# A change to a kernel

A Trainium2 kernel in raw Bass. Each change is traced through the code before it is run; then its result is given, and at the end why.

## The inputs

The reference program's inputs, by name, type and shape:

~~~text
x: float32 [2, 1024, 256]
ctx_1024: float32 [2, 154, 256]
mask_BxSxS2_fk1: float32 [2, 1024, 154]
mask_BxS_ff1: float32 [2, 1024]
mask_BxS2_ik0: int32 [2, 154]
g_xattn: float32 [2]
g_ffn: float32 [2]
L0_xattn_Wq: float32 [256, 256]
L0_xattn_bq: float32 [256]
L0_xattn_Wk: float32 [256, 256]
L0_xattn_bk: float32 [256]
L0_xattn_Wv: float32 [256, 256]
L0_xattn_bv: float32 [256]
L0_xattn_Wo: float32 [256, 256]
L0_xattn_bo: float32 [256]
L0_ffn_W_up: float32 [1024, 256]
L0_ffn_W_down: float32 [256, 1024]
L0_ffn_W_q: float32 [512, 256]
L0_ffn_keys: float32 [4, 64, 2, 64]
L0_ffn_down_embed: float32 [1024, 256]
L0_ffn_up_embed: float32 [1024, 256]
L1_xattn_Ws: float32 [256, 256]
L1_xattn_W: float32 [256, 256]
L1_xattn_w: float32 [256, 1]
L1_xattn_b: float32 [1, 256]
L1_xattn_Wcw: float32 [1, 256]
L1_xattn_bcw: float32 [1]
L1_xattn_Wcb: float32 [1, 256]
L1_xattn_bcb: float32 [1]
L1_ffn_router_w: float32 [8, 256]
L1_ffn_w1: float32 [8, 1024, 256]
L1_ffn_b1: float32 [8, 1024]
L1_ffn_w2: float32 [8, 256, 1024]
L1_ffn_b2: float32 [8, 256]
~~~

## The kernel

This version passes the check below. Parts that the changes do not touch are left out, as marked.

~~~python
from contextlib import ExitStack
import numpy as np
import concourse.bass as bass
from concourse import mybir
ALU = mybir.AluOpType
ACT = mybir.ActivationFunctionType
F32 = mybir.dt.float32
BF16 = mybir.dt.bfloat16
I32 = mybir.dt.int32
U32 = mybir.dt.uint32
AX = mybir.AxisListType
P = 128
B, S, D = 2, 1024, 256
M = 154
NT = B * S // P
NTB = S // P
DC = D // P
H, HD = 16, 16
HG = P // HD
MT = M - P
TQ = 4
FF = 1024
FC = FF // P
PH, NK = 4, 64
NE = 1024
NX = NE // NK
MASKED = -(2.0 ** 100)
FAR = 3.0e38
EPS = 1e-5
NTU = 4
UN = NTU * P
UNITS = NT // NTU
IT, TI = 4, 39
TR = 10
RI = 4 * TR
R = IT * RI
RING = 13
E = 8
PLACES = B * S
PLACE_TILES = PLACES // P
GROUPS = [(0, 8, 0), (8, 4, 1), (12, 4, 1)]
NG = 8
STAGES = [9, 17, 2 * B * S // P + E - 1]
MOE_TILES = STAGES[-1]
LAST_TILES = STAGES[2] - STAGES[1]
REGION = E * PLACES + P
META = D
RW = D + 8
SLOTS = 8
VW = 32
NEG = -1e30
def build(nc, t, out):
    ctx = ExitStack()
    with ctx:
        WORDS = 53200
        arena = ctx.enter_context(nc.sbuf_tensor("arena", [P, WORDS], F32))
        top = [0]
        def words(n, at=None):
            o = top[0] if at is None else at
            if at is None:
                top[0] += n
            assert o + n <= WORDS, (o, n)
            return arena[:, o:o + n]
        def sem(name):
            return ctx.enter_context(nc.semaphore(name))
# ... lines 66 to 85 left out
        before = words(P)
# ... lines 87 to 89 left out
        bias_up = words(E * FC)
# ... lines 91 to 115 left out
        front0 = top[0]
# ... lines 117 to 188 left out
        gap0 = front0 + 2 * DC * FF
        hid_t = [words(FF, gap0 + k * FF) for k in range(2)]
        bias_y = words(E * D, gap0 + 2 * FF)
        rows_w = [words(GROUPS[g][1] * RW, gap0 + 2 * FF + E * D + at * RW).rearrange("p (i d) -> p i d", i=GROUPS[g][1])
                  for g, at in ((0, 0), (1, NG), (2, 0))]
        move0 = gap0 + 2 * FF + E * D + (NG + NTU) * RW
        row_in = [words(RW, move0 + k * RW) for k in range(2)]
        row_out = [words(D, move0 + 2 * RW + k * D) for k in range(2)]
        row_t = words(D, move0 + 2 * RW + 2 * D)
        assert move0 + 2 * RW + 3 * D <= front0 + E * DC * FF
        rho_back = [words(2 * UN, feat0 + u * DC * UN).rearrange("p (k n) -> p k n", k=2) for u in range(UNITS)]
        zero_rows = rho_rows[:, 0:RW]
        assert NT * M + DC * B * M <= PH * NE
        mask = big2[:, 0:NT * M]
        ctx_t = big2[:, NT * M:NT * M + DC * B * M].rearrange("p (c m) -> p c m", c=DC)
        stage = words(4 * S, ring0).rearrange("p (k n) -> p k n", k=4)
        wk = stage[:, 0, 0:512].rearrange("p (c n) -> p c n", c=DC)
        wv = stage[:, 0, 512:1024].rearrange("p (c n) -> p c n", c=DC)
        w_txt = stage[:, 1, 0:512].rearrange("p (c n) -> p c n", c=DC)
# ... lines 208 to 212 left out
        rho_d = nc.dram_tensor("rho_d", (UNITS, R, UN), F32, kind="Internal").ap()
        rows_d = nc.dram_tensor("rows_d", (REGION, RW), F32, kind="Internal").ap()
        sum_d = out
        pa = ctx.enter_context(nc.psum_tensor("pa", [P, 4, 512], F32))
        pf = ctx.enter_context(nc.psum_tensor("pf", [P, 3, 512], F32))
        pr = ctx.enter_context(nc.psum_tensor("pr", [P, 512], F32))[:, :]
        pa_flat = pa[:, :, :].rearrange("p k n -> p (k n)")
        gate_acc = [pf[:, 2, :], pr]
        hid_acc = pa_flat[:, 0:FF]
# ... lines 222 to 318 left out
        x_kept = [sem(f"x_kept_{g}") for g in range(len(GROUPS))]
        y_added = sem("y_added")
        scattered = [sem(f"scattered_{g}") for g in range(len(GROUPS))]
        row_landed = [sem(f"row_landed_{k}") for k in range(2)]
        bias_y_in = sem("bias_y_in")
        row_turned = sem("row_turned")
        row_t_ready = sem("row_t_ready")
        hid_made = sem("hid_made")
        hid_ready = sem("hid_ready")
        y_made = sem("y_made")
        y_ready = sem("y_ready")
        y_stored = [sem(f"y_stored_{k}") for k in range(2)]
        stored = sem("stored")
        CONSTS = 8
        TABLES = 11
        A_STEPS = 4
        F_STEPS = 20
        N_STEPS = 2
        G_STEPS = 1
        ORDER = [(r, c, j) for r in range(TR) for c in range(DC) for j in range(4) if 4 * r + j < TI]
        ROUND = len(ORDER)
        HALF = R // 2
        ROUND_AT = [0, 4, 8]
        KEEP_AT = 13
        FUSED = [(4, 1, 0, 0, 0, 0), (5, 1, 0, 1, 0, 1), (6, 2, 0, 2, 1, 1), (8, 4, 1, 0, 1, 1), (12, 1, 2, 0, 1, 1),
                 (13, 1, 2, 1, 1, None), (14, 1, 2, 2, None, None), (15, 1, 2, 3, None, None)]
        block = ctx.enter_context(nc.Block())
        @block.sync
        def _(sp):
            small = [(ctx_t, t["ctx_t"]), (w_txt, t["w_txt"]), (wk, t["wk_t"]), (wv, t["wv_t"]), (b_txt, t["b_txt"]),
                     (bk, t["bk"]), (ident, t["ident"]), (even_odd, t["even_odd"])]
            assert len(small) == CONSTS
            for dst, src in small:
# ... lines 352 to 372 left out
            sp.dma_start(rows_d.rearrange("(i p) d -> p i d", p=P),
                         zero_rows.unsqueeze(1).broadcast_to([P, REGION // P, RW])).then_inc(zeroed, 16)
            def rho_round(u, it):
                sp.wait_ge(rho_ready, it + u * IT + 2)
                for j in range(4):
                    sp.dma_start(rho_d[u, bass.ds(it * RI + j * TR, TR), :], rho_rows[32 * j:32 * j + TR, :]).then_inc(rho_out, 16)
            def rho_load(u):
                sp.wait_ge(rho_out, 64 * IT * (u + 1) + 64)
# ... lines 381 to 386 left out
            for e in range(E):
                sp.dma_start(w2[:, e * FC * D:(e + 1) * FC * D], t["w2"][:, e * FC * D:(e + 1) * FC * D]).then_inc(experts_in, 16)
            sp.dma_start(bias_y, t["bias_y"].partition_broadcast(P)).then_inc(bias_y_in, 16)
            def keep_x(g):
                i0, n, b = GROUPS[g]
                sp.wait_ge(var4_ready, g + 1)
                sp.dma_start(sum_d[i0 * P:(i0 + n) * P, :].rearrange("(i p) d -> p i d", p=P), x[:, i0:i0 + n, :]).then_inc(x_kept[g], 16)
# ... lines 394 to 396 left out
            owner_i = owner[0:1, :].bitcast(I32)
            def load_w1(m):
                if m in (0, *STAGES):
                    sp.wait_ge(tiles_ready, 1 + sum(m >= hi for hi in STAGES))
                e = sp.value_load(owner_i[:, m:m + 1], min_val=0, max_val=E - 1)
                sp.dma_start(w1[m % 2], t["w1"][bass.ds(e, 1), :, :].rearrange("e p n -> (e p) n")).then_inc(w1_in[m % 2], 16)
            def load_rows(m):
                if m in (0, *STAGES):
                    g = sum(m >= hi for hi in STAGES)
                    sp.wait_ge(tiles_ready, 1 + g)
                    sp.wait_ge(scattered[g], 32 * GROUPS[g][1])
                at = bass.ds(sp.value_load(tile_at_i[:, m:m + 1], min_val=0, max_val=REGION // P - 1) * P, P)
                sp.dma_start(row_in[m % 2], rows_d[at, :]).then_inc(row_landed[m % 2], 16)
            def expert_tile(m):
                if m + 3 < MOE_TILES:
                    sp.wait_ge(hid_made, m * 2 + 4)
                    load_w1(m + 3)
                if m == KEEP_AT:
                    keep_x(2)
                if m + 4 < MOE_TILES:
                    sp.wait_ge(row_turned, m + 3)
                    sp.wait_ge(row_t_ready, m + 3)
                    load_rows(m + 4)
            load_w1(0)
            load_w1(1)
            load_rows(0)
            load_rows(1)
            keep_x(1)
            sp.wait_ge(row_turned, 1)
            sp.wait_ge(row_t_ready, 1)
            load_rows(2)
            sp.wait_ge(hid_made, 2)
            load_w1(2)
            sp.wait_ge(row_turned, 2)
            sp.wait_ge(row_t_ready, 2)
            load_rows(3)
            for m in range(MOE_TILES):
                expert_tile(m)
                if m in ROUND_AT:
                    rho_round(UNITS - 1, ROUND_AT.index(m) + 1)
                    if m == ROUND_AT[-1]:
                        rho_load(UNITS - 1)
            for k in range(2):
                sp.wait_ge(y_stored[k], 16 * ((MOE_TILES + 1 - k) // 2))
        @block.gpsimd
        def _(pool):
            pool.memset(v_main[:, :, :, :], 0.0)
# ... lines 444 to 493 left out
            def rstd_rows(g):
                n = GROUPS[g][1]
                pool.wait_ge(var4_ready, g + 1)
                nc.gpsimd.tensor_tensor(rstd4[:, 0:n], var4[:, 0:n], neg_half[:, 0:n], ALU.pow).then_inc(rstd4_ready, 1)
            def scatter_rows(g):
                i0, n, b = GROUPS[g]
                pool.wait_ge(slots_ready, g + 1)
                for m in range(n):
                    for k in range(2):
                        at = k * NT + i0 + m
                        pool.indirect_dma_start(out=rows_d, out_offset=bass.IndirectOffsetOnAxis(ap=slots[:, at:at + 1].bitcast(U32), axis=0),
                                                in_=rows_w[g][:, m, :], in_offset=None).then_inc(scattered[g], 16)
            def add_rows(m):
                pool.wait_ge(y_ready, m + 1)
                if m in (0, *STAGES):
                    pool.wait_ge(x_kept[sum(m >= hi for hi in STAGES)], 16)
                if m > 0:
                    pool.wait_ge(y_stored[(m - 1) % 2], 16 * ((m + 1) // 2))
                token = row_token[:, m % SLOTS:m % SLOTS + 1].bitcast(U32)
                pool.indirect_dma_start(out=sum_d, out_offset=bass.IndirectOffsetOnAxis(ap=token, axis=0),
                                        in_=row_out[m % 2], in_offset=None, compute_op=ALU.add, bounds_check=B * S - 1, oob_is_err=False).then_inc(y_stored[m % 2], 16)
            rstd_rows(0)
            scatter_rows(0)
            rstd_rows(1)
            add_rows(0)
            add_rows(1)
            scatter_rows(1)
            for m in range(2, 13):
                add_rows(m)
            rstd_rows(2)
            for m in range(13, 16):
                add_rows(m)
            scatter_rows(2)
            for m in range(16, MOE_TILES):
                add_rows(m)
        @block.scalar
        def _(act):
            tables = [(gate[:, 0:4], t["gates"].partition_broadcast(P)), (bv, t["bv"].partition_broadcast(P)),
                      (gate_w, t["gate_w"]), (bq, t["bq"]), (bo, t["bo"].partition_broadcast(P)),
                      (q_mask, t["q_mask"].partition_broadcast(P)), (w_rho, t["w_rho"]),
                      (gate_bias, t["gate_bias"].partition_broadcast(P)), (w_router, t["w_router"]),
                      (before, t["before"]), (bias_up, t["bias_up"])]
            assert len(tables) == TABLES
            for dst, src in tables:
                act.dma_start(dst, src).then_inc(tables_in, 16)
            act.wait_ge(tables_in, 16 * TABLES)
            nc.scalar.activation(gate[:, 4:8], gate[:, 0:4], ACT.Tanh).then_inc(gates_on, 1)
            def att_exp(i, g):
                act.wait_ge(shifted, i * 2 + g + 1)
                p = prob[:, g, :]
                nc.scalar.activation(p, p, ACT.Exp, scale=0.25).then_inc(exp_done, 1)
            def ffn_up(i):
                act.wait_ge(up_made, i + 1)
                nc.scalar.activation(up_act, pf_flat[:, 0:FF], ACT.Tanh, scale=0.5).then_inc(up_tanh, 1)
            def ffn_up_silu(i):
                act.wait_ge(up_made, i + 1)
                nc.scalar.activation(up_t, pf_flat[:, 0:FF], ACT.Silu).then_inc(up_ready, 1)
            def ffn_last_silu(i):
                act.wait_ge(u_ready, i * 3 + 1)
                nc.scalar.activation(grid_rep, grid_b, ACT.Silu).then_inc(u_tanh, 1)
            def ffn_u_silu(i, g):
                act.wait_ge(u_ready, i * 3 + g + 2)
                h = slice(g * 2 * NE, (g + 1) * 2 * NE)
                nc.scalar.activation(big1[:, h], big1[:, h], ACT.Silu).then_inc(u_tanh, 1)
            def ffn_exp(i):
                act.wait_ge(e_in_ready, i + 1)
                nc.scalar.activation(e_in[:, :, :], e_in[:, :, :], ACT.Exp).then_inc(e_done, 1)
            def ffn_last(i):
                act.wait_ge(u_ready, i * 3 + 1)
                nc.scalar.activation(grid_rep, grid_b, ACT.Tanh, scale=0.5).then_inc(u_tanh, 1)
            def ffn_u(i, g):
                act.wait_ge(u_ready, i * 3 + g + 2)
                if g == 0:
                    act.wait_ge(down_made, i + 1)
                h = slice(g * 2 * NE, (g + 1) * 2 * NE)
                nc.scalar.activation(big2[:, h], big1[:, h], ACT.Tanh, scale=0.5).then_inc(u_tanh, 1)
            def att_prob_t(i, k):
                act.wait_ge(prob_turned, i * 5 + k + 1)
                rows = TQ * MT if k == 0 else P
                if k >= 3:
                    act.wait_ge(pv_done, i * 4 + k - 2)
                slot = 0 if k == 0 else 1 + k % 2
                nc.scalar.copy(prob_t[0:rows, slot, :], pa[0:rows, k % 2, :]).then_inc(prob_t_ready, 1)
            def att_o(i):
                act.wait_ge(pv_done, i * 4 + 4)
                nc.scalar.copy(o_t[:, :, :].rearrange("p q n -> p (q n)"), pa[:, 2, :]).then_inc(o_ready, 1)
            def ffn_w_t(i, k):
                act.wait_ge(w_turned, i * 2 + k + 1)
                nc.scalar.copy(big2[:, 512 * k:512 * k + 512], pf[:, 0, :]).then_inc(w_t_ready, 1)
            def ffn_pq(i):
                act.wait_ge(pq_made, i + 1)
                nc.scalar.copy(pq_t, pa[:, 3, :]).then_inc(pq_ready, 1)
            def tanh_rows(u, it, k0, k1):
                for k in range(k0, k1):
                    r, c, j = ORDER[k]
                    act.wait_ge(h_used, (it + u * IT) * ROUND + k + 1)
                    tt = it * TI + (u * NTU // NTB * M + 4 * r + j)
                    col = txt_bias[:, c, tt:tt + 1] if isinstance(tt, int) else txt_bias[:, c, bass.ds(tt, 1)]
                    nc.scalar.activation(ring[:, k % RING, :], feat_t[:, u, c, :], ACT.Tanh, bias=col).then_inc(h_ready, 1)
            def front_plain(i):
                j, l = i + 1, i + 2
# ... lines 595 to 637 left out
            with act.Fori(0, NTU) as i:
                front_plain(i)
            act.wait_ge(setup_read, 1)
            act.wait_ge(v_rest_in, 16 * TQ * B)
            for i0, n, u, it0, b2, b3 in FUSED:
                act.wait_ge(feat_done, (u + 1) * NTU)
                with act.Fori(0, n) as k:
                    front_tanh(k + i0, (u, k + it0), b2 is not None)
            act.wait_ge(feat_done, NT)
            def attend_exp(g):
                act.wait_ge(att1_in, g + 1)
                r = rho_t[:, 0:GROUPS[g][1] * R]
                nc.scalar.activation(r, r, ACT.Exp).then_inc(att1_exp, 1)
            def attend_gates(g):
                act.wait_ge(gates_in, g + 1)
                r = gates3[:, 0:2 * GROUPS[g][1]]
                nc.scalar.activation(r, r, ACT.Tanh).then_inc(gates_tanh, 1)
            def picks_exp_of(g):
                act.wait_ge(picks_in, g + 1)
                r = pick_p[:, GROUPS[g][0] * E:(GROUPS[g][0] + GROUPS[g][1]) * E]
                nc.scalar.activation(r, r, ACT.Exp).then_inc(picks_exp, 1)
            owner_i = owner[0:1, :].bitcast(I32)
            def gelu(m):
                if m in (0, *STAGES):
                    act.wait_ge(tiles_ready, 1 + sum(m >= hi for hi in STAGES))
                e = act.value_load(owner_i[:, m:m + 1], min_val=0, max_val=E - 1)
                for f in range(FC):
                    if f % 4 == 0:
                        act.wait_ge(hid_made, m * 2 + f // 4 + 1)
                    n = slice(f * P, (f + 1) * P)
                    v = nc.scalar.activation(hid_t[m % 2][:, n], hid_acc[:, n], ACT.Gelu_apprx_tanh,
                                             bias=bias_up[:, bass.ds(e * FC + f, 1)])
                    if f % 4 == 3:
                        v.then_inc(hid_ready, 1)
            L = UNITS - 1
            tanh_rows(L, 0, 0, 10)
            attend_exp(0)
            tanh_rows(L, 0, 10, 24)
            attend_gates(0)
            tanh_rows(L, 0, 24, 62)
            picks_exp_of(0)
            tanh_rows(L, 0, 62, ROUND)
            tanh_rows(L, 1, 0, 10)
            attend_exp(1)
            tanh_rows(L, 1, 10, 22)
            attend_gates(1)
            tanh_rows(L, 1, 22, 40)
            gelu(0)
            tanh_rows(L, 1, 40, 56)
            picks_exp_of(1)
            gelu(1)
            tanh_rows(L, 1, 56, 72)
            gelu(2)
            tanh_rows(L, 1, 72, ROUND)
            for it in range(2, IT):
                tanh_rows(L, it, 0, 12)
                for k in range(4):
                    gelu(4 * it - 5 + k)
                    tanh_rows(L, it, 18 * k + 12, min(18 * k + 30, ROUND))
            gelu(11)
            attend_exp(2)
            gelu(12)
            attend_gates(2)
            for m in range(13, 17):
                gelu(m)
            picks_exp_of(2)
            for m in range(17, MOE_TILES):
                gelu(m)
        @block.vector
        def _(dve):
            steps = [0]
            def link(ins):
                steps[0] += 1
                ins.then_inc(setup_step, 1)
                dve.wait_ge(setup_step, steps[0])
            dve.sem_inc(rho_ready, 1)
# ... lines 714 to 775 left out
            nc.vector.memset(carrier, 0.0).then_inc(setup_read, 1)
            def att_link(i, n, ins, plain=False):
                ins.then_inc(a_step, 1)
                dve.wait_ge(a_step, i * A_STEPS + n)
                if plain:
                    nc.vector.memset(carrier, 0.0)
            def ffn_link(i, n, ins, plain=False):
                ins.then_inc(f_step, 1)
                dve.wait_ge(f_step, i * F_STEPS + n)
                if plain:
                    nc.vector.memset(carrier, 0.0)
            def first_link(i, n, ins, plain=False):
                ins.then_inc(g_step, 1)
                dve.wait_ge(g_step, i * G_STEPS + n)
                if plain:
                    nc.vector.memset(carrier, 0.0)
            def norm_link(i, n, ins, plain=False):
                ins.then_inc(n_step, 1)
                dve.wait_ge(n_step, i * N_STEPS + n)
                if plain:
# ... lines 796 to 980 left out
            def rho_round(u, it):
                n = it + u * IT
                dve.wait_ge(h_used, (n + 1) * ROUND + RING)
                dve.wait_ge(rho_out, n * 64 + 64)
                nc.vector.tensor_copy(rho_rows, pr).then_inc(rho_ready, 1)
# ... lines 986 to 1139 left out
            def attend_scores(g):
                i0, n, b = GROUPS[g]
                rt = rho_t[:, 0:n * R]
                dve.wait_ge(rho_turned, g + 1)
                late_link(nc.vector.tensor_tensor(rt.rearrange("p (k i n) -> p k i n", k=n // 2, i=2),
                                                  pa[:, 4 - n // 2:4, 0:2 * R].rearrange("p k (i n) -> p k i n", i=2),
                                                  q_bias[:, b, :].unsqueeze(1).unsqueeze(1).broadcast_to([P, n // 2, 2, R]), ALU.add))
                rt = rt.rearrange("p (i n) -> p i n", i=n)
                late_link(nc.vector.tensor_reduce(mx[:, 0:n], rt, AX.X, ALU.max))
                nc.vector.tensor_tensor(rt, rt, mx[:, 0:n].unsqueeze(2).broadcast_to([P, n, R]), ALU.subtract).then_inc(att1_in, 1)
            def attend_dots(g):
                i0, n, b = GROUPS[g]
                rt = rho_t[:, 0:n * R].rearrange("p (i n) -> p i n", i=n)
                rw = rho_w[:, 0:n * R].rearrange("p (i n) -> p i n", i=n)
                dot = dots[:, 2 * NG:2 * NG + 2 * n].rearrange("p (k i) -> p k i", k=2)
                g3 = gates3[:, 0:2 * n].rearrange("p (k i) -> p k i", k=2)
                dve.wait_ge(att1_exp, g + 1)
                nc.vector.tensor_reduce(den[:, 0:n], rt, AX.X, ALU.add)
                for k in range(2):
                    late_link(nc.vector.tensor_tensor(rw, rt, gate_rows[:, k, b, :].unsqueeze(1).broadcast_to([P, n, R]), ALU.mult))
                    late_link(nc.vector.tensor_reduce(dot[:, k, :], rw, AX.X, ALU.add))
                late_link(nc.vector.reciprocal(den[:, 0:n], den[:, 0:n]))
                late_link(nc.vector.tensor_tensor(g3, dot, den[:, 0:n].unsqueeze(1).broadcast_to([P, 2, n]), ALU.mult))
                nc.vector.tensor_tensor(g3, g3, gate_bias.unsqueeze(2).broadcast_to([P, 2, n]), ALU.add).then_inc(gates_in, 1)
            def post(g):
                i0, n, b = GROUPS[g]
                own, gw, gb, shift = gates3[:, 0:2 * n], gates3[:, 0:n], gates3[:, n:2 * n], gates3[:, 2 * NG:2 * NG + n]
                dve.wait_ge(gates_tanh, g + 1)
                late_link(nc.vector.tensor_scalar(own, own, gate[:, 5:6], None, ALU.mult))
                late_link(nc.vector.tensor_tensor(gw, gw, rstd3[:, i0:i0 + n], ALU.mult))
                late_link(nc.vector.tensor_tensor(shift, gw, mean3[:, i0:i0 + n], ALU.mult))
                nc.vector.tensor_scalar(gw, gw, 1.0, None, ALU.add)
                late_link(nc.vector.tensor_tensor(gb, gb, shift, ALU.subtract))
                for m in range(n):
                    v = nc.vector.tensor_scalar(x[:, i0 + m, :], x[:, i0 + m, :], gw[:, m:m + 1], gb[:, m:m + 1], ALU.mult, ALU.add)
                late_link(v)
                for m in range(n):
                    v = nc.vector.bn_stats(bn4[:, 6 * m:6 * m + 6], x[:, i0 + m, :])
                late_link(v)
                for m in range(n):
                    v = nc.vector.bn_aggr(stat4[:, 2 * m:2 * m + 2], bn4[:, 6 * m:6 * m + 6])
                late_link(v)
                s4 = stat4[:, 0:2 * n].rearrange("p (m k) -> p m k", k=2)
                nc.vector.tensor_scalar(var4[:, 0:n].unsqueeze(2), s4[:, :, 1:2], EPS, None, ALU.add).then_inc(var4_ready, 1)
            def post_rows(g):
                i0, n, b = GROUPS[g]
                dve.wait_ge(rstd4_ready, g + 1)
                if g == 2:
                    dve.wait_ge(scattered[0], 32 * GROUPS[0][1])
                for m in range(n):
                    nc.vector.tensor_scalar(rows_w[g][:, m, 0:D], x[:, i0 + m, :], stat4[:, 2 * m:2 * m + 1], rstd4[:, m:m + 1],
                                            ALU.subtract, ALU.mult).then_inc(rows4_ready, 1)
            def post_rows_t(g):
                i0, n, b = GROUPS[g]
                for k in range(n // 2):
                    dve.wait_ge(rows4_turned, i0 // 2 + k + 1)
                    nc.vector.tensor_copy(rows_t[:, 2 * k:2 * k + 2, :].rearrange("p i n -> p (i n)"), pa[:, 4 - n // 2 + k, :]).then_inc(rows4_t_ready, 1)
            def route_parts(g):
                n = GROUPS[g][1]
                return [route[:, k * NG * E:k * NG * E + n * E] for k in range(8)], [
                    route[:, k * NG * E:k * NG * E + n * E].rearrange("p (i e) -> p i e", i=n) for k in range(8)]
            def route_picks(g):
                i0, n, b = GROUPS[g]
                part, v3 = route_parts(g)
# ... lines 1204 to 1223 left out
                nc.vector.tensor_tensor(picked, part[2], part[3], ALU.add).then_inc(pick_ready, 1)
            def route_gates(g):
                i0, n, b = GROUPS[g]
                part, v3 = route_parts(g)
                p3 = pick_p[:, i0 * E:(i0 + n) * E].rearrange("p (i e) -> p i e", i=n)
                d0, d1 = dots[:, 0:n], dots[:, NG:NG + n]
                pk = picks[:, 0:2 * n].rearrange("p (i k) -> p i k", k=2)
                nc.vector.tensor_copy(rows_w[g][:, :, META:META + 1], token_no[:, i0:i0 + n].unsqueeze(2))
                nc.vector.tensor_copy(rows_w[g][:, :, META + 1:META + 3], v3[1][:, :, 0:2])
                dve.wait_ge(picks_exp, g + 1)
                late_link(nc.vector.tensor_reduce(d0, p3, AX.X, ALU.add))
                late_link(nc.vector.reciprocal(d0, d0))
                late_link(nc.vector.tensor_tensor(pk, p3[:, :, 0:2], d0.unsqueeze(2).broadcast_to([P, n, 2]), ALU.mult))
                late_link(nc.vector.tensor_reduce(d1, pk, AX.X, ALU.add))
                late_link(nc.vector.tensor_scalar(d1, d1, 1e-8, None, ALU.add))
                late_link(nc.vector.reciprocal(d1, d1))
                late_link(nc.vector.tensor_tensor(pk, pk, d1.unsqueeze(2).broadcast_to([P, n, 2]), ALU.mult))
                nc.vector.tensor_scalar(rows_w[g][:, :, META + 3:META + 5], pk, gate[:, 7:8], None, ALU.mult)
            def route_places(g):
                i0, n, b = GROUPS[g]
                part, v3 = route_parts(g)
                place, total, first, mine = v3[4], v3[6], v3[7], v3[0]
                dve.wait_ge(ranks_made, g + 1)
                nc.vector.tensor_copy(part[4], pa[:, 3, 0:n * E])
                nc.vector.tensor_copy(first[:, 0, :], count)
                late_link(nc.vector.tensor_copy(part[6], pa[:, 3, n * E:2 * n * E]))
                for m in range(1, n):
                    late_link(nc.vector.tensor_tensor(first[:, m, :], first[:, m - 1, :], total[:, m - 1, :], ALU.add))
                nc.vector.tensor_tensor(count, first[:, n - 1, :], total[:, n - 1, :], ALU.add)
                late_link(nc.vector.tensor_tensor(place, place, first, ALU.add))
                late_link(nc.vector.tensor_tensor(place, place, place0.unsqueeze(1).broadcast_to([P, n, E]), ALU.add))
                for k in range(2):
                    d0 = dots[:, 2 * NG + k * n:2 * NG + k * n + n]
                    late_link(nc.vector.tensor_tensor(mine, v3[2 + k], place, ALU.mult))
                    late_link(nc.vector.tensor_reduce(d0, mine, AX.X, ALU.add))
                    v = nc.vector.tensor_copy(slots[:, k * NT + i0:k * NT + i0 + n].bitcast(I32), d0)
                v.then_inc(slots_ready, 1)
            def lay_tiles(s):
                lo, hi = (0, *STAGES)[s], STAGES[s]
                n, final = hi - lo, hi == MOE_TILES
# ... lines 1264 to 1296 left out
            owner_i = owner[0:1, :].bitcast(I32)
            def take_rows(m):
                row = row_in[m % 2]
                slot = slice(m % SLOTS, m % SLOTS + 1)
                dve.wait_ge(row_turned, m + 1)
                nc.vector.tensor_scalar(row_token[:, slot].bitcast(I32), row[:, META:META + 1], float(B * S), None, ALU.add)
                nc.vector.scalar_tensor_tensor(row_match, row[:, META + 1:META + 3], owner_f[:, m:m + 1], row[:, META + 3:META + 5],
                                               ALU.is_equal, ALU.mult, accum_out=row_gate[:, slot])
                nc.vector.tensor_copy(row_t, pf[:, 0, 0:D]).then_inc(row_t_ready, 1)
            def take_y(m):
                par = m % 2
                slot = slice(m % SLOTS, m % SLOTS + 1)
                if m in (0, *STAGES):
                    dve.wait_ge(tiles_ready, 1 + sum(m >= hi for hi in STAGES))
                e = dve.value_load(owner_i[:, m:m + 1], min_val=0, max_val=E - 1)
                dve.wait_ge(y_made, m + 1)
                if m >= 2:
                    dve.wait_ge(y_stored[par], m // 2 * 16)
                nc.vector.tensor_tensor(row_out[par], y_acc[par], bias_y[:, bass.ds(e * D, D)], ALU.add).then_inc(y_added, 1)
                dve.wait_ge(y_added, m + 1)
                nc.vector.tensor_scalar(row_out[par], row_out[par], row_gate[:, slot], None, ALU.mult).then_inc(y_ready, 1)
            L = UNITS - 1
            attend_scores(0)
            attend_dots(0)
            post(0)
            post_rows(0)
            post_rows_t(0)
            route_picks(0)
            route_gates(0)
            route_places(0)
            lay_tiles(0)
            rho_round(L, 0)
            attend_scores(1)
            attend_dots(1)
            post(1)
            dve.wait_ge(bias_y_in, 16)
            dve.wait_ge(tiles_ready, 1)
            take_rows(0)
            take_rows(1)
            post_rows(1)
            post_rows_t(1)
            take_rows(2)
            take_y(0)
            route_picks(1)
            route_gates(1)
            take_rows(3)
            take_y(1)
            route_places(1)
            lay_tiles(1)
            take_rows(4)
            rho_round(L, 1)
            take_y(2)
            for m in range(3, 7):
                take_rows(m + 2)
                take_y(m)
            rho_round(L, 2)
            for m in range(7, 11):
                take_rows(m + 2)
                take_y(m)
            rho_round(L, 3)
            m = 11
            take_rows(m + 2)
            take_y(m)
            attend_scores(2)
            take_rows(m + 3)
            attend_dots(2)
            take_y(m + 1)
            take_rows(m + 4)
            post(2)
            take_y(m + 2)
            take_rows(m + 5)
            post_rows(2)
            take_y(m + 3)
            post_rows_t(2)
            route_picks(2)
            route_gates(2)
            take_y(m + 4)
            route_places(2)
            lay_tiles(2)
            take_y(m + 5)
            take_rows(m + 6)
            take_rows(m + 7)
            for m in range(STAGES[1], MOE_TILES):
                if m + 2 < MOE_TILES:
                    take_rows(m + 2)
                take_y(m)
        @block.tensor
        def _(pe):
            mm = nc.tensor.matmul
            turn = nc.tensor.transpose
            pe.sem_inc(h_used, RING)
# ... lines 1388 to 1526 left out
            def tanh_rows(u, it, k0, k1):
                n0 = (it + u * IT) * ROUND
                for k in range(k0, k1, 4):
                    m = min(4, ROUND - k)
                    if k == 0:
                        pe.wait_ge(rho_ready, it + u * IT + 1)
                    pe.wait_ge(h_ready, n0 + k + m)
                    for kk in range(k, k + m):
                        r, c, j = ORDER[kk]
                        last = c == DC - 1 and 4 * (r + 1) + j >= TI
                        v = mm(pr[32 * j:32 * j + 32, :], window[:, c, 31 - r:63 - r], ring[:, kk % RING, :],
                               start=r == 0 and c == 0, stop=last)
                    v.then_inc(h_used, m)
# ... lines 1540 to 1669 left out
            for i0, n, u, it0, b2, b3 in FUSED:
                with pe.Fori(0, n) as k:
                    front_tanh(k + i0 if i0 < NT - 1 else i0, b2, b3, (u, k + it0))
            def rho_turn(g):
                i0, n, b = GROUPS[g]
                for u in range(i0 // NTU, (i0 + n) // NTU):
                    pe.wait_ge(rho_in[u], 16)
                if g == 0:
                    pe.wait_ge(feat_done, NT)
                else:
                    pe.wait_ge(slots_ready, g)
                for m in range(n):
                    u, c = (i0 + m) // NTU, (i0 + m) % NTU
                    for k in range(2):
                        at = (m % 2) * R + k * HALF
                        v = turn(pa[:, 4 - n // 2 + m // 2, at:at + HALF], rho_back[u][0:HALF, k, c * P:(c + 1) * P], ident[0:HALF, 0:HALF])
                v.then_inc(rho_turned, 1)
            def rows4_turn(g):
                i0, n, b = GROUPS[g]
                for k in range(n // 2):
                    pe.wait_ge(rows4_ready, i0 + 2 * k + 2)
                    for m in range(2 * k, 2 * k + 2):
                        for c in range(DC):
                            v = turn(pa[:, 4 - n // 2 + k, ((m % 2) * DC + c) * P:((m % 2) * DC + c + 1) * P],
                                     rows_w[g][:, m, c * P:(c + 1) * P], ident)
                    v.then_inc(rows4_turned, 1)
            def router(g):
                i0, n, b = GROUPS[g]
                pe.wait_ge(rows4_t_ready, (i0 + n) // 2)
                for m in range(n):
                    for c in range(DC):
                        v = mm(pa[:, 2, m * E:(m + 1) * E], rows_t[:, m, c * P:(c + 1) * P], w_router[:, c, :], start=c == 0, stop=c == 1)
                v.then_inc(router_made, 1)
            def ranks(g):
                T = GROUPS[g][1] * E
                picked = route[:, 5 * NG * E:5 * NG * E + T]
                pe.wait_ge(pick_ready, g + 1)
                mm(pa[:, 3, 0:T], before, picked, start=True, stop=True)
                mm(pa[:, 3, T:2 * T], ones, picked, start=True, stop=True).then_inc(ranks_made, 1)
            owner_i = owner[0:1, :].bitcast(I32)
            def turn_rows(m):
                pe.wait_ge(row_landed[m % 2], m // 2 * 16 + 16)
                for c in range(DC):
                    v = turn(pf[:, 0, c * P:(c + 1) * P], row_in[m % 2][:, c * P:(c + 1) * P], ident)
                v.then_inc(row_turned, 1)
            def up(m):
                pe.wait_ge(row_t_ready, m + 1)
                pe.wait_ge(w1_in[m % 2], m // 2 * 16 + 16)
                for f in range(FC):
                    if f % 4 == 0 and m > 0:
                        pe.wait_ge(hid_ready, m * 2 - 1 + f // 4)
                    for k in range(DC):
                        v = mm(hid_acc[:, f * P:(f + 1) * P], w1[m % 2][:, k * FF + f * P:k * FF + (f + 1) * P],
                               row_t[:, k * P:(k + 1) * P], start=k == 0, stop=k == 1)
                    if f % 4 == 3:
                        v.then_inc(hid_made, 1)
            def up_next(m):
                if m + 1 < MOE_TILES:
                    up(m + 1)
                if m + 2 < MOE_TILES:
                    turn_rows(m + 2)
            def down(m):
                if m in (0, *STAGES):
                    pe.wait_ge(tiles_ready, 1 + sum(m >= hi for hi in STAGES))
                e = pe.value_load(owner_i[:, m:m + 1], min_val=0, max_val=E - 1)
                if m >= 2:
                    pe.wait_ge(y_ready, m - 1)
                for f in range(FC):
                    if f % 4 == 0:
                        pe.wait_ge(hid_ready, m * 2 + f // 4 + 1)
                    v = mm(y_acc[m % 2], hid_t[m % 2][:, f * P:(f + 1) * P], w2[:, bass.ds((e * FC + f) * D, D)], start=f == 0, stop=f == FC - 1)
                v.then_inc(y_made, 1)
            def expert_tile(m):
                up_next(m)
                down(m)
            L = UNITS - 1
            rho_turn(0)
            tanh_rows(L, 0, 0, 44)
            rows4_turn(0)
            tanh_rows(L, 0, 44, 56)
            router(0)
            tanh_rows(L, 0, 56, 64)
            ranks(0)
            tanh_rows(L, 0, 64, ROUND)
            tanh_rows(L, 1, 0, 4)
            rho_turn(1)
            tanh_rows(L, 1, 4, 28)
            pe.wait_ge(experts_in, 16 * E)
            turn_rows(0)
            up(0)
            turn_rows(1)
            tanh_rows(L, 1, 28, 36)
            rows4_turn(1)
            tanh_rows(L, 1, 36, 44)
            up_next(0)
            router(1)
            tanh_rows(L, 1, 44, 52)
            down(0)
            ranks(1)
            tanh_rows(L, 1, 52, 60)
            up_next(1)
            tanh_rows(L, 1, 60, 68)
            down(1)
            tanh_rows(L, 1, 68, 72)
            up_next(2)
            tanh_rows(L, 1, 72, ROUND)
            down(2)
            for it in range(2, IT):
                for k in range(4):
                    m = 4 * it - 5 + k
                    a = 20 * k
                    tanh_rows(L, it, a, a + 8)
                    up_next(m)
                    tanh_rows(L, it, a + 8, min(a + 16, ROUND))
                    down(m)
                    tanh_rows(L, it, min(a + 16, ROUND), min(a + 20, ROUND))
            expert_tile(11)
            rho_turn(2)
            expert_tile(12)
            expert_tile(13)
            expert_tile(14)
            rows4_turn(2)
            up(16)
            router(2)
            down(15)
            ranks(2)
            down(16)
            turn_rows(17)
            up(17)
            turn_rows(18)
            for m in range(17, MOE_TILES):
                expert_tile(m)
def kernel(**inputs):
    import concourse.bacc as bacc
    from concourse.bass_utils import run_bass_kernel_spmd
    a = {k: np.asarray(v) for k, v in inputs.items()}
    def chunks(w):
        return np.ascontiguousarray(w.reshape(-1, P, w.shape[-1]).transpose(1, 0, 2))
# ... lines 1808 to 1841 left out
    for name, v in lay.items():
        v = np.ascontiguousarray(v)
        arrays["in_" + name] = v
        t[name] = nc.dram_tensor("in_" + name, v.shape, mybir.dt.from_np(v.dtype), kind="ExternalInput").ap()
    out = nc.dram_tensor("out_0", (B * S, D), F32, kind="ExternalOutput").ap()
# ... lines 1847 to 1850 left out
~~~

## The check

Each version is built for the chip and then run in the instruction-level simulator with its race detector on. The run must end, and the outputs must be finite and agree with the reference within bounds. A version can fail by a data race, a semaphore race, a deadlock, NaN or inf, wrong values, a read of memory that it has not written, or a refusal by the build. The simulator fills memory that was never written with NaN and refuses most reads of bytes that still belong to an earlier tile.

## Change 1, to the kernel above

~~~diff
--- before.py
+++ after.py
@@ -47,6 +47,8 @@
 META = D
 RW = D + 8
 SLOTS = 8
+GELU_C = 0.7978845608028654
+GELU_A = 0.044715
 VW = 32
 NEG = -1e30
 def build(nc, t, out):
@@ -195,7 +197,8 @@
         row_in = [words(RW, move0 + k * RW) for k in range(2)]
         row_out = [words(D, move0 + 2 * RW + k * D) for k in range(2)]
         row_t = words(D, move0 + 2 * RW + 2 * D)
-        assert move0 + 2 * RW + 3 * D <= front0 + E * DC * FF
+        bend = words(FF, move0 + 2 * RW + 3 * D)
+        assert move0 + 2 * RW + 3 * D + FF <= front0 + E * DC * FF
         rho_back = [words(2 * UN, feat0 + u * DC * UN).rearrange("p (k n) -> p k n", k=2) for u in range(UNITS)]
         zero_rows = rho_rows[:, 0:RW]
         assert NT * M + DC * B * M <= PH * NE
@@ -325,6 +328,10 @@
         row_t_ready = sem("row_t_ready")
         hid_made = sem("hid_made")
         hid_ready = sem("hid_ready")
+        bend_ready = sem("bend_ready")
+        bend_tanh = sem("bend_tanh")
+        bend_step = sem("bend_step")
+        bend_out = sem("bend_out")
         y_made = sem("y_made")
         y_ready = sem("y_ready")
         y_stored = [sem(f"y_stored_{k}") for k in range(2)]
@@ -338,8 +345,8 @@
         ORDER = [(r, c, j) for r in range(TR) for c in range(DC) for j in range(4) if 4 * r + j < TI]
         ROUND = len(ORDER)
         HALF = R // 2
+        EARLY = 9
         ROUND_AT = [0, 4, 8]
-        KEEP_AT = 13
         FUSED = [(4, 1, 0, 0, 0, 0), (5, 1, 0, 1, 0, 1), (6, 2, 0, 2, 1, 1), (8, 4, 1, 0, 1, 1), (12, 1, 2, 0, 1, 1),
                  (13, 1, 2, 1, 1, None), (14, 1, 2, 2, None, None), (15, 1, 2, 3, None, None)]
         block = ctx.enter_context(nc.Block())
@@ -405,33 +412,33 @@
                     g = sum(m >= hi for hi in STAGES)
                     sp.wait_ge(tiles_ready, 1 + g)
                     sp.wait_ge(scattered[g], 32 * GROUPS[g][1])
+                if m >= 2:
+                    sp.wait_ge(row_turned, m - 1)
+                    sp.wait_ge(row_t_ready, m - 1)
                 at = bass.ds(sp.value_load(tile_at_i[:, m:m + 1], min_val=0, max_val=REGION // P - 1) * P, P)
                 sp.dma_start(row_in[m % 2], rows_d[at, :]).then_inc(row_landed[m % 2], 16)
-            def expert_tile(m):
-                if m + 3 < MOE_TILES:
-                    sp.wait_ge(hid_made, m * 2 + 4)
-                    load_w1(m + 3)
-                if m == KEEP_AT:
-                    keep_x(2)
-                if m + 4 < MOE_TILES:
-                    sp.wait_ge(row_turned, m + 3)
-                    sp.wait_ge(row_t_ready, m + 3)
-                    load_rows(m + 4)
+            def next_w1(m):
+                if m < MOE_TILES:
+                    if m >= 2:
+                        sp.wait_ge(hid_made, m * 2 - 2)
+                    load_w1(m)
             load_w1(0)
             load_w1(1)
             load_rows(0)
             load_rows(1)
+            load_rows(2)
+            next_w1(2)
+            load_rows(3)
             keep_x(1)
-            sp.wait_ge(row_turned, 1)
-            sp.wait_ge(row_t_ready, 1)
-            load_rows(2)
-            sp.wait_ge(hid_made, 2)
-            load_w1(2)
-            sp.wait_ge(row_turned, 2)
-            sp.wait_ge(row_t_ready, 2)
-            load_rows(3)
             for m in range(MOE_TILES):
-                expert_tile(m)
+                next_w1(m + 3)
+                if m == STAGES[1] - 4:
+                    keep_x(2)
+                if m == STAGES[1] - 2:
+                    load_rows(m + 2)
+                    load_rows(m + 3)
+                if m + 4 < MOE_TILES and m + 4 not in (STAGES[1], STAGES[1] + 1):
+                    load_rows(m + 4)
                 if m in ROUND_AT:
                     rho_round(UNITS - 1, ROUND_AT.index(m) + 1)
                     if m == ROUND_AT[-1]:
@@ -515,16 +522,14 @@
             rstd_rows(0)
             scatter_rows(0)
             rstd_rows(1)
-            add_rows(0)
-            add_rows(1)
             scatter_rows(1)
-            for m in range(2, 13):
+            for m in range(11):
                 add_rows(m)
             rstd_rows(2)
-            for m in range(13, 16):
-                add_rows(m)
+            add_rows(11)
+            add_rows(12)
             scatter_rows(2)
-            for m in range(16, MOE_TILES):
+            for m in range(13, MOE_TILES):
                 add_rows(m)
         @block.scalar
         def _(act):
@@ -669,39 +674,42 @@
                                              bias=bias_up[:, bass.ds(e * FC + f, 1)])
                     if f % 4 == 3:
                         v.then_inc(hid_ready, 1)
+            def bend_gelu(m):
+                for h in range(2):
+                    act.wait_ge(bend_ready, m * 2 + h + 1)
+                    w = bend[:, h * 512:(h + 1) * 512]
+                    nc.scalar.activation(w, w, ACT.Tanh).then_inc(bend_tanh, 1)
             L = UNITS - 1
             tanh_rows(L, 0, 0, 10)
             attend_exp(0)
             tanh_rows(L, 0, 10, 24)
             attend_gates(0)
-            tanh_rows(L, 0, 24, 62)
+            tanh_rows(L, 0, 24, 66)
             picks_exp_of(0)
-            tanh_rows(L, 0, 62, ROUND)
+            tanh_rows(L, 0, 66, ROUND)
             tanh_rows(L, 1, 0, 10)
             attend_exp(1)
-            tanh_rows(L, 1, 10, 22)
+            tanh_rows(L, 1, 10, 24)
             attend_gates(1)
-            tanh_rows(L, 1, 22, 40)
-            gelu(0)
-            tanh_rows(L, 1, 40, 56)
+            tanh_rows(L, 1, 24, 52)
             picks_exp_of(1)
-            gelu(1)
-            tanh_rows(L, 1, 56, 72)
-            gelu(2)
-            tanh_rows(L, 1, 72, ROUND)
+            tanh_rows(L, 1, 52, 68)
+            bend_gelu(0)
+            tanh_rows(L, 1, 68, ROUND)
             for it in range(2, IT):
-                tanh_rows(L, it, 0, 12)
+                tanh_rows(L, it, 0, 14)
                 for k in range(4):
-                    gelu(4 * it - 5 + k)
-                    tanh_rows(L, it, 18 * k + 12, min(18 * k + 30, ROUND))
+                    bend_gelu(4 * it - 7 + k)
+                    tanh_rows(L, it, 18 * k + 14, min(18 * k + 32, ROUND))
+            gelu(9)
+            gelu(10)
+            attend_exp(2)
             gelu(11)
-            attend_exp(2)
+            attend_gates(2)
             gelu(12)
-            attend_gates(2)
-            for m in range(13, 17):
-                gelu(m)
+            gelu(13)
             picks_exp_of(2)
-            for m in range(17, MOE_TILES):
+            for m in range(14, MOE_TILES):
                 gelu(m)
         @block.vector
         def _(dve):
@@ -1315,6 +1323,28 @@
                 nc.vector.tensor_tensor(row_out[par], y_acc[par], bias_y[:, bass.ds(e * D, D)], ALU.add).then_inc(y_added, 1)
                 dve.wait_ge(y_added, m + 1)
                 nc.vector.tensor_scalar(row_out[par], row_out[par], row_gate[:, slot], None, ALU.mult).then_inc(y_ready, 1)
+            def bend_gelu(m):
+                e = dve.value_load(owner_i[:, m:m + 1], min_val=0, max_val=E - 1)
+                x_half = hid_t[m % 2]
+                for h in range(2):
+                    at = slice(h * 512, (h + 1) * 512)
+                    dve.wait_ge(hid_made, m * 2 + h + 1)
+                    for f in range(4 * h, 4 * h + 4):
+                        n = slice(f * P, (f + 1) * P)
+                        v = nc.vector.tensor_scalar(x_half[:, n], hid_acc[:, n], bias_up[:, bass.ds(e * FC + f, 1)], 0.5, ALU.add, ALU.mult)
+                    bend_link(v)
+                    bend_link(nc.vector.tensor_tensor(bend[:, at], x_half[:, at], x_half[:, at], ALU.mult))
+                    bend_link(nc.vector.tensor_scalar(bend[:, at], bend[:, at], 8.0 * GELU_A * GELU_C, 2.0 * GELU_C, ALU.mult, ALU.add))
+                    nc.vector.tensor_tensor(bend[:, at], bend[:, at], x_half[:, at], ALU.mult).then_inc(bend_ready, 1)
+                for h in range(2):
+                    at = slice(h * 512, (h + 1) * 512)
+                    dve.wait_ge(bend_tanh, m * 2 + h + 1)
+                    nc.vector.scalar_tensor_tensor(x_half[:, at], bend[:, at], 1.0, x_half[:, at], ALU.add, ALU.mult).then_inc(bend_out, 1)
+            bends = [0]
+            def bend_link(ins):
+                bends[0] += 1
+                ins.then_inc(bend_step, 1)
+                dve.wait_ge(bend_step, bends[0])
             L = UNITS - 1
             attend_scores(0)
             attend_dots(0)
@@ -1324,58 +1354,58 @@
             route_picks(0)
             route_gates(0)
             route_places(0)
+            rho_round(L, 0)
             lay_tiles(0)
-            rho_round(L, 0)
             attend_scores(1)
             attend_dots(1)
             post(1)
+            post_rows(1)
+            post_rows_t(1)
+            route_picks(1)
+            route_gates(1)
+            route_places(1)
             dve.wait_ge(bias_y_in, 16)
             dve.wait_ge(tiles_ready, 1)
             take_rows(0)
             take_rows(1)
-            post_rows(1)
-            post_rows_t(1)
+            lay_tiles(1)
+            bend_gelu(0)
             take_rows(2)
+            rho_round(L, 1)
             take_y(0)
-            route_picks(1)
-            route_gates(1)
-            take_rows(3)
-            take_y(1)
-            route_places(1)
-            lay_tiles(1)
-            take_rows(4)
-            rho_round(L, 1)
-            take_y(2)
-            for m in range(3, 7):
+            for m in range(1, EARLY):
+                bend_gelu(m)
                 take_rows(m + 2)
+                if m == 4:
+                    rho_round(L, 2)
+                if m == 8:
+                    rho_round(L, 3)
                 take_y(m)
-            rho_round(L, 2)
-            for m in range(7, 11):
-                take_rows(m + 2)
-                take_y(m)
-            rho_round(L, 3)
-            m = 11
-            take_rows(m + 2)
-            take_y(m)
+            take_rows(11)
+            take_y(9)
             attend_scores(2)
-            take_rows(m + 3)
+            take_rows(12)
             attend_dots(2)
-            take_y(m + 1)
-            take_rows(m + 4)
+            take_y(10)
+            take_rows(13)
             post(2)
-            take_y(m + 2)
-            take_rows(m + 5)
+            take_y(11)
+            take_rows(14)
             post_rows(2)
-            take_y(m + 3)
             post_rows_t(2)
+            take_y(12)
+            take_rows(15)
             route_picks(2)
             route_gates(2)
-            take_y(m + 4)
             route_places(2)
+            take_y(13)
+            take_rows(16)
             lay_tiles(2)
-            take_y(m + 5)
-            take_rows(m + 6)
-            take_rows(m + 7)
+            take_y(14)
+            take_y(15)
+            take_y(16)
+            take_rows(17)
+            take_rows(18)
             for m in range(STAGES[1], MOE_TILES):
                 if m + 2 < MOE_TILES:
                     take_rows(m + 2)
@@ -1712,12 +1742,17 @@
                 for c in range(DC):
                     v = turn(pf[:, 0, c * P:(c + 1) * P], row_in[m % 2][:, c * P:(c + 1) * P], ident)
                 v.then_inc(row_turned, 1)
+            def wait_hid(m, h):
+                if m < EARLY:
+                    pe.wait_ge(bend_out, m * 2 + h + 1)
+                else:
+                    pe.wait_ge(hid_ready, (m - EARLY) * 2 + h + 1)
             def up(m):
                 pe.wait_ge(row_t_ready, m + 1)
                 pe.wait_ge(w1_in[m % 2], m // 2 * 16 + 16)
                 for f in range(FC):
                     if f % 4 == 0 and m > 0:
-                        pe.wait_ge(hid_ready, m * 2 - 1 + f // 4)
+                        wait_hid(m - 1, f // 4)
                     for k in range(DC):
                         v = mm(hid_acc[:, f * P:(f + 1) * P], w1[m % 2][:, k * FF + f * P:k * FF + (f + 1) * P],
                                row_t[:, k * P:(k + 1) * P], start=k == 0, stop=k == 1)
@@ -1736,7 +1771,7 @@
                     pe.wait_ge(y_ready, m - 1)
                 for f in range(FC):
                     if f % 4 == 0:
-                        pe.wait_ge(hid_ready, m * 2 + f // 4 + 1)
+                        wait_hid(m, f // 4)
                     v = mm(y_acc[m % 2], hid_t[m % 2][:, f * P:(f + 1) * P], w2[:, bass.ds((e * FC + f) * D, D)], start=f == 0, stop=f == FC - 1)
                 v.then_inc(y_made, 1)
             def expert_tile(m):
@@ -1744,55 +1779,55 @@
                 down(m)
             L = UNITS - 1
             rho_turn(0)
-            tanh_rows(L, 0, 0, 44)
+            tanh_rows(L, 0, 0, 48)
             rows4_turn(0)
-            tanh_rows(L, 0, 44, 56)
+            tanh_rows(L, 0, 48, 60)
             router(0)
-            tanh_rows(L, 0, 56, 64)
+            tanh_rows(L, 0, 60, 72)
             ranks(0)
-            tanh_rows(L, 0, 64, ROUND)
+            tanh_rows(L, 0, 72, ROUND)
             tanh_rows(L, 1, 0, 4)
             rho_turn(1)
-            tanh_rows(L, 1, 4, 28)
+            tanh_rows(L, 1, 4, 36)
+            rows4_turn(1)
+            tanh_rows(L, 1, 36, 44)
+            router(1)
+            tanh_rows(L, 1, 44, 52)
+            ranks(1)
+            tanh_rows(L, 1, 52, 60)
             pe.wait_ge(experts_in, 16 * E)
             turn_rows(0)
             up(0)
             turn_rows(1)
-            tanh_rows(L, 1, 28, 36)
-            rows4_turn(1)
-            tanh_rows(L, 1, 36, 44)
+            tanh_rows(L, 1, 60, ROUND)
             up_next(0)
-            router(1)
-            tanh_rows(L, 1, 44, 52)
             down(0)
-            ranks(1)
-            tanh_rows(L, 1, 52, 60)
-            up_next(1)
-            tanh_rows(L, 1, 60, 68)
-            down(1)
-            tanh_rows(L, 1, 68, 72)
-            up_next(2)
-            tanh_rows(L, 1, 72, ROUND)
-            down(2)
             for it in range(2, IT):
                 for k in range(4):
-                    m = 4 * it - 5 + k
+                    m = 4 * it - 7 + k
                     a = 20 * k
                     tanh_rows(L, it, a, a + 8)
                     up_next(m)
                     tanh_rows(L, it, a + 8, min(a + 16, ROUND))
+                    if k == 3:
+                        tanh_rows(L, it, a + 16, ROUND)
                     down(m)
-                    tanh_rows(L, it, min(a + 16, ROUND), min(a + 20, ROUND))
+                    if k < 3:
+                        tanh_rows(L, it, a + 16, a + 20)
+            expert_tile(9)
+            rho_turn(2)
+            expert_tile(10)
             expert_tile(11)
-            rho_turn(2)
-            expert_tile(12)
-            expert_tile(13)
+            up_next(12)
+            rows4_turn(2)
+            down(12)
+            router(2)
+            up_next(13)
+            ranks(2)
+            down(13)
             expert_tile(14)
-            rows4_turn(2)
             up(16)
-            router(2)
             down(15)
-            ranks(2)
             down(16)
             turn_rows(17)
             up(17)
~~~

### Trace

1. Diff, in order.
 - Constants `GELU_C` and `GELU_A`.
 - `bend`: FF words after `row_t`, with a widened assert.
 - Semaphores `bend_ready`, `bend_tanh`, `bend_step`, `bend_out`. `EARLY = 9`; `KEEP_AT` removed.
 - SP: the `row_turned`/`row_t_ready` waits move into `load_rows`, and `next_w1` replaces `expert_tile`. Rows 17 and 18 load at m=15, and `keep_x(2)` stays at m=13.
 - Pool: `scatter_rows(1)` precedes all adds; `rstd_rows(2)` follows add 10; `scatter_rows(2)` follows add 12.
 - ACT: Tanh on `bend` for tiles 0..8, `gelu` from tile 9.
 - DVE: new `bend_gelu` and a reordered tail.
 - PE: `wait_hid`, and a reordered schedule.

2. Space. `gap0 = front0 + 4096`, and `move0` adds 2048 + 2048 + 12*264 = 7264, giving front0 + 11360. Rows in, rows out and `row_t` take 528 + 768, so `bend` covers front0 + 12656..13680. The limit is front0 + 16384, so the assert holds. `bend` is disjoint from `hid_t`, `rows_w`, `row_in`, `row_out` and `row_t`. The earlier tenants of that range are in lines left out.

3. Arithmetic. With u = acc + bias, `x_half` = u/2 and its square is u²/4. The next line gives 2·A·C·u² + 2C, and times u/2 that is C(u + A·u³). Then (tanh + 1)·u/2 is the tanh form of Gelu, which `Gelu_apprx_tanh` computed. `bias_up` is a [P,1] f32 pointer scalar beside an immediate. Only `hid_acc` is in PSUM, a single PSUM input. The output is SBUF f32, so the operands are legal.

4. Same-engine reads after writes in `bend_gelu`. The Trainium skill's VectorE page says a DVE result read by the next DVE op needs a semaphore. The four `tensor_scalar` ops end in `bend_link(v)`, the square and the scale are each linked, and the product increments `bend_ready`. ACT waits `m * 2 + h + 1`, and DVE waits `bend_tanh` before the final op. Every link in the chain is waited on. `bends` is a Python count, and every `bend_step` increment has its own wait.

5. Does `bias_up` have a DVE ordering? ACT waits `tables_in` for 16*11 before any `att1_exp` increment, and DVE waits `att1_exp` in `attend_dots(0)`. That orders the load.

6. PSUM. `hid_acc` is `pa` banks 0 and 1, with f 0..3 filling bank 0 exactly. DVE reads bank 0 at `hid_made` 2m+1 while PE writes bank 1. `up(m+1)` re-enters each bank only after `wait_hid(m, f // 4)`. Groups 1 and 2 use banks 2 and 3 only (`4 - n // 2`). `rho_turn(2)` waits `slots_ready` 2, after DVE has read bank 3. The place of `y_acc` is left out.

7. `hid_t` reuse. `bend_gelu(m+2)` follows `take_y(m+1)` on DVE, whose `y_made` covers `down(m)`. The handover `gelu(9)` writes `hid_t[1]`: it waits `hid_made` 19, from `up(9)`, issued after `down(7)`; the TensorE page gives matmuls completion in program order. `gelu(10)` waits 21, from `up(10)`, after `down(8)`. Both are ordered.

8. Counts at the switch. `gelu(9)` makes `hid_ready` 1 and 2, and `wait_hid(9,h)` asks h+1. `up(9)` asks `bend_out` 17 and 18, which `bend_gelu(8)` produces. They match.

9. Could ACT and PE lock over the ring of 13 in round 1? ROUND is 78. ACT stops at 52 for `picks_exp_of(1)`; PE needs 44 for `router(1)`. ACT stops at 68 for `bend_gelu(0)`; index 67 needs 55 uses and PE has 60 before `up(0)`. DVE reaches `bend_gelu(0)` after `take_rows(1)`, and PE issues `turn_rows(1)` before tanh 60. Round 0 also fits: ACT stops at 66 and PE routes at 60. No cycle shows in either.

10. Rounds 2 and 3. ACT stops at 14, 32, 50, 68; PE reaches `up_next` at 8, 28, 48, 68. ACT's last indices need 1, 20, 38 and 56 uses. At k=3 the 68 produced exactly meet the 68 PE consumes. `bend_gelu(m)` needs `take_y(m-1)`, hence `down(m-1)`, which PE issues earlier. PE chunks start on multiples of 4, as `m = min(4, ROUND - k)` requires.

11. `rho_round(L,2)` at m=4 needs all of round 2 before `take_y(4)`. PE runs tanh 76..78 under `if k == 3` before `down(4)`. SP stored round 1 at m=0 after `hid_made` 4 and `row_turned` 3, both from `up_next(0)`. Round 3 at m=8 repeats the pattern.

12. SP row loads. `load_rows(2)` waits both counts at 1, and `load_rows(17)` waits 16, covering row 15, the previous tenant of `row_in[1]`. `next_w1(m)` waits 2m-2, the end of `up(m-2)`, so `w1` is free. At m=14, `next_w1(17)` blocks on `tiles_ready` 3; rows 16 and weights 16 were issued at m=12 and m=13, so PE and DVE can reach `lay_tiles(2)`. At m=15, `next_w1(18)` needs 34, from `up(16)`, then rows 17, 18 and 19 follow turns already reachable.

13. Tail cycle check. `post(2)` needs `gates_tanh` 3, after `gelu(11)`. `rstd_rows(2)` needs add 10, whose `take_y(10)` precedes `post(2)`. `take_rows(14)` needs `up(13)`, hence `gelu(12)`, which ACT runs after those gates. `ranks(2)` needs `route_picks(2)`, after `take_rows(15)`, whose turn is in `up_next(13)` earlier on PE. `take_y(14)` needs adds through 12, before `scatter_rows(2)`; `take_y(15)` needs add 13, after it, and `slots_ready` 3 is already set.

14. `row_t`: `take_rows(m)` waits `row_turned` m+1, and PE issues each turn after `up(m-1)`, including 16 (after `up(15)`), 17 and 18. Token slots: `take_rows(18)` reuses slot 2 of tile 10, whose add completed before add 12, required by `take_y(14)`.

15. Does `scatter_rows(1)` racing stage 0 row loads matter? Group 0 makes 2048 rows over 8 experts, so at least 16-7 = 9 tiles are full, which is stage 0's size. Later ranks start at `count` and should land beyond them; the choice of tiles lies in omitted `lay_tiles` lines. `load_rows(9)` waits `scattered[1]` 128. Tile 9's add waits `x_kept[1]` and tile 17's waits `x_kept[2]`.

16. Weighing: no fault was followed to the end. The riskiest access is the reuse of `hid_acc` across DVE, ACT and PE, closed by `wait_hid(m - 1, f // 4)`. The next risk is a slot cycle, closed by the ACT and PE positions in steps 9 and 10. Omitted `lay_tiles` lines leave some doubt. The forecast is a pass.

Verdict before the run: it passes the check (chance of passing: 84 in 100).

### Result

The version passed the check. It also gave the right result on a Trainium2 chip.

## Why change 1 passed

A near version failed with a semaphore race:

~~~text
SemaphoreRace: Activation (I-5530) increments semaphore 213:hid_ready from 18 to 19 and is not ordered after PE (I-16091)'s wait for it >= 18, which can be met by DVE (I-10956) (incremented it to 18) and also by this update: on hardware the wait may pass after either.
~~~

From that version to this one:

~~~diff
--- before.py
+++ after.py
@@ -332,4 +332,5 @@
         bend_tanh = sem("bend_tanh")
         bend_step = sem("bend_step")
+        bend_out = sem("bend_out")
         y_made = sem("y_made")
         y_ready = sem("y_ready")
@@ -1339,5 +1340,5 @@
                     at = slice(h * 512, (h + 1) * 512)
                     dve.wait_ge(bend_tanh, m * 2 + h + 1)
-                    nc.vector.scalar_tensor_tensor(x_half[:, at], bend[:, at], 1.0, x_half[:, at], ALU.add, ALU.mult).then_inc(hid_ready, 1)
+                    nc.vector.scalar_tensor_tensor(x_half[:, at], bend[:, at], 1.0, x_half[:, at], ALU.add, ALU.mult).then_inc(bend_out, 1)
             bends = [0]
             def bend_link(ins):
@@ -1742,4 +1743,9 @@
                     v = turn(pf[:, 0, c * P:(c + 1) * P], row_in[m % 2][:, c * P:(c + 1) * P], ident)
                 v.then_inc(row_turned, 1)
+            def wait_hid(m, h):
+                if m < EARLY:
+                    pe.wait_ge(bend_out, m * 2 + h + 1)
+                else:
+                    pe.wait_ge(hid_ready, (m - EARLY) * 2 + h + 1)
             def up(m):
                 pe.wait_ge(row_t_ready, m + 1)
@@ -1747,5 +1753,5 @@
                 for f in range(FC):
                     if f % 4 == 0 and m > 0:
-                        pe.wait_ge(hid_ready, m * 2 - 1 + f // 4)
+                        wait_hid(m - 1, f // 4)
                     for k in range(DC):
                         v = mm(hid_acc[:, f * P:(f + 1) * P], w1[m % 2][:, k * FF + f * P:k * FF + (f + 1) * P],
@@ -1766,5 +1772,5 @@
                 for f in range(FC):
                     if f % 4 == 0:
-                        pe.wait_ge(hid_ready, m * 2 + f // 4 + 1)
+                        wait_hid(m, f // 4)
                     v = mm(y_acc[m % 2], hid_t[m % 2][:, f * P:(f + 1) * P], w2[:, bass.ds((e * FC + f) * D, D)], start=f == 0, stop=f == FC - 1)
                 v.then_inc(y_made, 1)
~~~

The easiest place to break is the handover at tile 9, where the producer of the finished hidden tile changes from DVE to ACT. `wait_hid` keeps it right: for `m < EARLY` PE waits on `bend_out`, which only DVE increments, and after that on `hid_ready`, which only ACT increments, counted from `(m - EARLY) * 2`.

In the near version DVE's `scalar_tensor_tensor` incremented `hid_ready`. Nine tiles give 18. PE asks for 18 twice: in `up(9)` at f = 4 (9*2-1+1) and in `down(8)` (8*2+1+1). The message does not say which wait is I-16091. Activation I-5530, 18 to 19, is likely the first half of `gelu(9)`. From PE that half needs only `hid_made` 19, incremented at f = 3 of `up(9)`, before either wait for 18. Up to there PE has needed only 17, so nothing orders the ACT increment after DVE's last half. ACT could supply the 18th count while the second half of `hid_t[0]` still lacks the final multiply, and `down(8)` could then read it. That outcome was not run.

The rule comes from the message: an increment that can also meet a wait must be ordered after it, or after the increments that the wait counts. In the kernel before the change, ACT alone incremented `hid_ready`.

The trace in hindsight. The forecast was right. Step 8 decided it: `gelu(9)` makes `hid_ready` 1 and 2 while `up(9)` asks `bend_out` 17 and 18, so each count has one producer. The trace never asks what one shared count would do.

Step 10 is false in "need 1, 20, 38 and 56 uses". The wait is `h_used` of k + 1 with 13 given at the start, so indices 13, 31, 49 and 67 need 1, 19, 37 and 55 uses. The conclusion stands, since PE has consumed 8, 28, 48 and 68 by `up_next`.

The simulator run finding no race settles, for the simulator, the doubts over the left-out `lay_tiles`, the place of `y_acc` and the earlier tenants of `bend`.

To carry over. When a change hands a tile from one engine to another part way through a loop, check whether both engines increment the semaphore the consumer counts, and whether the second engine's first increment is ordered after the consumer's last wait on the first engine's, or after the first engine's last increment.
